# A change to a kernel

A Trainium2 kernel in raw Bass. Each change is traced through the code before it is run; then its result is given, and at the end why.

## The inputs

From the reference program:

~~~python
kernel_name = 'mk_adaln_d2_jaxref_r4_410e2c'
~~~

The reference program's inputs, by name, type and shape:

~~~text
L0_attn_x: float32 [8, 512, 256]
L0_attn_W_qkv: float32 [768, 256]
L0_attn_b_qkv: float32 [768]
L0_attn_W_out: float32 [256, 256]
L0_attn_b_out: float32 [256]
L0_ffn_cn_w1: float32 [256, 256]
L0_ffn_cn_b1: float32 [256]
L0_ffn_cn_w2: float32 [256, 128]
L0_ffn_cn_b2: float32 [128]
L0_ffn_cn_w3: float32 [128, 64]
L0_ffn_cn_b3: float32 [64]
L0_ffn_cn_w4: float32 [64, 1]
L0_ffn_cn_b4: float32 [1]
L0_ffn_gc_w1: float32 [256, 128]
L0_ffn_gc_b1: float32 [128]
L0_ffn_gc_w2: float32 [128, 64]
L0_ffn_gc_b2: float32 [64]
L0_ffn_gc_w3: float32 [64, 1]
L0_ffn_gc_b3: float32 [1]
L0_ffn_adaptive_range: float32 [1]
L0_c: float32 [8, 256]
L0_wmod: float32 [256, 1536]
L1_attn_W_qkv: float32 [3072, 256]
L1_attn_W_out: float32 [256, 512]
L1_ffn_gate_w: float32 [8, 256]
L1_ffn_w1: float32 [8, 256, 1024]
L1_ffn_w2: float32 [8, 1024, 256]
L1_c: float32 [8, 256]
L1_wmod: float32 [256, 1536]
~~~

## The kernel

This version passes the check below. Parts that the changes do not touch are left out, as marked.

~~~python
from itertools import chain
import concourse.bass as bass
from concourse import mybir
F32 = mybir.dt.float32
BF16 = mybir.dt.bfloat16
I32 = mybir.dt.int32
U32 = mybir.dt.uint32
ALU = mybir.AluOpType
ACT = mybir.ActivationFunctionType
AX = mybir.AxisListType
P = 128
B, T, D = 8, 512, 256
NT = T // P
KC = D // P
EPS = 1e-5
H0, HD0, LB = 16, 16, 64
NBLK = T // LB
NR = P // 32
H1, HD1 = 8, 64
NHP = H1 // 2
CH1 = H1 * HD1
NU = NHP * NT
E, F = 8, 1024
FC = F // P
CAP = 2 * T // E
NQ = B // 2
FIRST = 4
BIG = 1e30
CYCLES = 3
SA, CA, GA, SB, CB, GB = (KC * i for i in range(6))
NMOD = 6 * KC
ROWS = [[GA], [GA, GB]]
GROUPS = [(0, 6), (6, 2)]
GROUP_ROWS = [slice(0, 6 * E), slice(64, 64 + 2 * E)]
def block0_chunks(b):
# ... lines 36 to 40 left out
    yield []
    yield [("ga0_load", b, 0), ("feat", b, 0)]
    for c in range(KC):
        yield [("kq", b, c)]
# ... lines 45 to 51 left out
        if 0 <= n - 2 < NBLK:
            yield [("pv0", b, n - 2)]
        if 0 <= n - 3 < NBLK:
            yield [("fold0", b, n - 3)]
    for pair in range(NT // 2):
        yield [("out0", b, pair)]
    yield [("stats", b, 1)]
    yield []
    yield [("norm", b, 1)]
    yield []
    yield [("feat", b, 1)]
    yield []
    for i in range(3):
        yield [("gc", b, i)]
    for cycle in range(CYCLES):
        yield [("cn1", b, cycle)]
        yield [("cn2", b, cycle)]
        yield [("cn3", b, cycle)]
        yield [("cn4", b, cycle)]
        yield []
        yield []
    yield [("gate0", b, 0)]
    yield []
    yield [("fin0", b, 0)]
    yield [("stats", b, 2)]
    yield []
    yield [("norm", b, 2)]
    yield []
    yield [("feat", b, 2)]
N0 = len(list(block0_chunks(0)))
def turn_end(b):
    yield True, 0.5, [("weigh", b, NU - 1), ("attend", b, NU - 2)]
    yield True, 0.9, [("turn", b, NU - 1)]
    yield True, 1.0, [("attend", b, NU - 1), ("o_out", b, NHP - 1)]
def look_chunks(b, hp):
    yield False, 1.2, [("term", b, hp)]
    for j in range(NT):
        yield j == NT - 1, 0.35 + 0.3 * j, [("look", b, (hp, j))]
def attention_chunks(b):
    last = list(turn_end(b - 1))
    for j in range(5):
        if b > 0 and j in (1, 2, 4):
            yield last[j // 2]
        yield True, 1.7, [("proj", b, (0, j))]
    for t in range(NT):
        yield True, 1.7, [("vc", b, t)]
        if t == 0:
            yield True, 0.5, [("turn_vu", b, 0)]
    yield from look_chunks(b, 0)
    for n in range(NU):
        hp, t = n // NT, n % NT
        steps = [("weigh", b, n - 1)] if n >= 1 else []
        yield False, 0.5 + 0.45 * t, steps + [("su", b, n)]
        yield t < NT - 1 or hp + 1 == NHP, 0.4 + 0.5 * t, [("sc", b, n)]
        if t == NT - 1 and hp + 1 < NHP:
            yield from look_chunks(b, hp + 1)
        if n >= 2:
            steps = [("attend", b, n - 2)]
            if n % NT == 1:
                steps.append(("o_out", b, hp - 1))
            yield True, 0.3 + 0.25 * ((n - 2) % NT), steps
        if t < 2:
            yield True, 0.8 + 0.4 * t, [("w", b, (hp, t))]
        if hp + 1 < NHP:
            for j in [[2, 3], [0, 1], [4], []][t]:
                yield True, 1.7, [("proj", b, (hp + 1, j))]
            if t == 2:
                yield True, 0.5, [("turn_vu", b, hp + 1)]
        if n >= 1:
            yield True, 0.25 + 0.25 * ((n - 1) % NT), [("turn", b, n - 1)]
# ... lines 122 to 138 left out
NTAIL = len(list(tail_chunks(0)))
def choose_chunks(group):
    yield []
    for i in range(CAP // 8):
        yield [("top", group, i)]
    yield [("rank", group, 0)]
    yield [("pos", group, 0)]
NCHOOSE = 19
def expert_units():
    units = []
    for n in range(E + FIRST):
        e = n % E
        if n < FIRST:
            pairs = range(NQ - 1)
        elif n < E:
            pairs = range(NQ)
        else:
            pairs = [NQ - 1]
        units += [(e, q, n) for q in pairs]
    return units
UNITS = expert_units()
NUNIT = len(UNITS)
LAST_OF = [max(m for m in range(NUNIT) if UNITS[m][2] == n) for n in range(E + FIRST)]
NBUF = 3
FIRST_LATE = min(m for m in range(NUNIT) if UNITS[m][1] == NQ - 1)
# ... lines 164 to 187 left out
def interleave(order, main, *others):
# ... lines 189 to 191 left out
    done = 0.0
    for free, weight, steps in main:
        order += steps
        done += weight
        for x in list(live):
            while x in live and free and x[3] / x[1] * x[2] * total < done:
                x[3] += 1
                chunk = next(x[0], None)
                if chunk is None:
                    live.remove(x)
                else:
                    order += chunk
    while live:
        for x in list(live):
            chunk = next(x[0], None)
            if chunk is None:
                live.remove(x)
            else:
                order += chunk
def late(n, chunks):
    for _ in range(n):
        yield []
    yield from chunks
def all_steps():
# ... lines 216 to 224 left out
    for b in range(B):
        others = []
        if b + 1 < B:
            others.append((block0_chunks(b + 1), N0, 0.9))
        else:
            chunks = [c for m in range(beside_last) for c in experts_chunks(m)]
            others.append((iter([[]] * 4 + chunks), 4 + len(chunks), 1.0))
        if b == B - 2:
            others.append((chain(late(6, tail_chunks(b - 1)), choose_chunks(0)), 6 + NTAIL + NCHOOSE, 0.95))
        elif b:
            others.append((late(6, tail_chunks(b - 1)), 6 + NTAIL, 0.6))
        interleave(order, attention_chunks(b), *others)
    main = [(True, 1.0, c) for m in range(beside_last, FIRST_LATE - 3) for c in experts_chunks(m)]
    interleave(order, main, (chain(tail_chunks(B - 1), choose_chunks(1)), NTAIL + NCHOOSE, 0.8))
    for m in range(FIRST_LATE - 3, NUNIT):
        for chunk in experts_chunks(m):
            order += chunk
    return order
PRODUCTS = {"feat": KC, "kq": 2, "v": 1, "sc0": 1, "tp0": 1, "pv0": 1, "fold0": 1, "out0": 1, "gc": 1, "cn1": KC,
            "cn2": 1, "cn3": 1, "cn4": 1, "fin0": NT // 2, "vc": 1, "proj": 1, "look": 2, "term": 2, "sc": 2, "turn_vu": 1, "w": 1,
            "out1": 1, "feat_t": KC, "gate": 1, "probs": 1, "pos": 1, "index": 1, "turn_x": 1, "hidden": 1,
            "output": 1, "cols": 1}
def products(step, b, n):
    if step == "rows":
        return len(ROWS[b])
    if step == "su":
        return su_banks(n % NT)
    if step == "turn":
        return turn_banks(n % NT)
    return PRODUCTS.get(step, 0)
def su_banks(t):
    return 1 if t < 1 else 2
def turn_banks(t):
    return 1 if t < 2 else 2
def place_of(banks, t, h):
    return (0, h * (t + 1) * P) if banks == 1 else (h, 0)
def psum_places(order):
    at, had = {}, [0] * 8
    turn = -1
    banks = (0, 1, 3, 4, 5, 6, 7)
    for step, b, n in order:
        for i in range(products(step, b, n)):
            turn += 1
            bank = banks[turn % len(banks)]
            had[bank] += 1
            at[step, b, n, i] = bank, had[bank]
    return at
def woff(t):
    return (None, 0, 2 * P, 5 * P)[t]
class Arena:
    def __init__(self, nc, at, end):
        self.nc, self.at, self.end = nc, (at + 31) // 32 * 32, end
    def __call__(self, name, shape, dtype=F32):
        size = 2 if dtype == BF16 else 4
        for n in shape[1:]:
            size *= n
        t = self.nc.alloc_sbuf_tensor_at(name, shape, dtype, offset=self.at)
        self.at += (size + 31) // 32 * 32
        assert self.at <= self.end, (name, self.at, self.end)
        return t
class Norm:
    def __init__(self, sb, name):
        self.stats = sb(name + "_stats", [P, NT, 6])
        self.mv = sb(name + "_mv", [P, NT, 2])
        self.rstd = sb(name + "_rstd", [P, NT])
        self.xn = sb(name + "_xn", [P, NT, D])
class Constants:
    def __init__(self, sb):
        self.ident = sb("ident", [P, P])
        self.identb = sb("identb", [P, P], BF16)
        self.above = sb("above", [P, P], BF16)
        self.fold = sb("fold", [P, LB])
        self.iota_i = sb("iota_i", [P, P], I32)
        self.iota = sb("iota", [P, P])
        self.tok_i = sb("tok_i", [P, 1], I32)
        self.tile_i = sb("tile_i", [P, NT], I32)
        self.parity = sb("parity", [P, 2])
        self.group = sb("group", [P, P // HD0])
        self.sign = sb("sign", [P, 1])
        self.ones = sb("ones", [3, P], BF16)
        self.power = sb("power", [P, NT])
class Modulation:
    def __init__(self, keep, sb, layer, w):
        n = f"m{layer}"
        self.w = w
        self.cols = keep(n + "cols", [P, B, NMOD])
        self.cT = sb(n + "cT", [P, KC, B])
        self.th = sb(n + "th", [P, KC, B])
        self.sil = sb(n + "sil", [P, KC, B])
        self.size = sb(n + "size", [P, B, NMOD])
        self.rows = sb(n + "rows", [B, len(ROWS[layer]) * D])
        self.rsize = sb(n + "rsize", [B, len(ROWS[layer]) * D])
class Block0:
    def __init__(self, sb):
        self.wqkv = sb("wqkv0", [P, KC, 3 * D])
        self.wout = sb("wout0", [P, KC, D])
        self.bq = sb("bq", [P, KC])
        self.bqp = sb("bqp", [P, KC, 2])
        self.bk = sb("bk", [P, KC])
        self.bv = sb("bv", [P, KC])
        self.bout = sb("bout", [3, D])
        self.bout_parts = sb("bout_parts", [3, D], BF16)
        self.w1 = sb("cw1", [P, KC, D])
        self.w2 = sb("cw2", [P, KC, P])
        self.w3 = sb("cw3", [P, 64])
        self.w4c = sb("cw4c", [64, 1])
        self.w4 = sb("cw4", [64, P])
        self.b1 = sb("cb1", [P, KC])
        self.b2 = sb("cb2", [P, 1])
        self.b3 = sb("cb3", [64, 1])
        self.b4 = sb("cb4", [P, 1])
        self.g1 = sb("gw1", [P, KC, P])
        self.g2 = sb("gw2", [P, 64])
        self.g3c = sb("gw3c", [64, 1])
        self.g3 = sb("gw3", [64, P])
        self.gb1 = sb("gb1", [P, 1])
        self.gb2 = sb("gb2", [64, 1])
        self.gb3 = sb("gb3", [P, 1])
        self.ar = sb("ar", [P, 1])
        self.sar = sb("sar", [P, 3])
        self.x = sb("x0", [P, NT, D])
        self.ga = sb("ga0", [P, D])
        self.norm = Norm(sb, "n0")
        self.tmp = self.norm.xn[:, 0:2, :]
        self.hT = sb("hT0", [P, KC, T])
        self.q = sb("q0", [P, KC, NBLK, 2, LB])
        self.k = sb("k0", [P, KC, NBLK, NR, LB])
        self.v = sb("v0", [P, NBLK, NR, 66])
        self.mx = [sb(f"mx0{i}", [P, NR * KC]) for i in range(2)]
        self.s = [sb(f"s0{i}", [P, NR, KC, LB]) for i in range(2)]
        self.pT = [sb(f"pT0{i}", [P, NR, P]) for i in range(2)]
        self.ri = [sb(f"ri0{i}", [P, NR, KC]) for i in range(2)]
        self.o = [sb(f"o0{i}", [P, KC, NR, 2, HD0]) for i in range(2)]
        self.sum = sb("sum0", [P, KC])
        self.gf = sb("gf", [P, 4])
        self.a1 = sb("a1", [P, KC, T])
        self.aT = self.a1
        self.a2 = sb("a2", [P, T])
        self.a3 = self.a2[0:64, :]
        self.tf = self.a2
class Block1:
    def __init__(self, sb):
        self.wout = sb("wout1", [P, NHP, D])
        self.wgate = sb("wgate", [P, KC, E])
        self.x = sb("x1s", [P, NT, D])
        self.ga = sb("ga1", [P, D])
        self.norm = Norm(sb, "n1")
        self.tmp = self.norm.xn[:, 0:2, :]
        self.oT = sb("oT1", [P, NHP, T])
        self.hTt = sb("hT1t", [P, KC, T])
        self.pr = sb("pr1", [P, B, NT, E])
        self.pm = sb("pm1", [P, NT, 3])
        self.rows = sb("rows", [96 + E, T])
        self.prT = self.rows[96:96 + E, :]
        self.left = sb("left", [GROUP_ROWS[1].stop, T])
        self.top = sb("top8", [GROUP_ROWS[1].stop, 8])
        self.rest = sb("rest", [P, NT, E])
        self.sel = sb("sel", [P, B, NT, E, 5], BF16)
        self.pos = sb("pos", [P, NT, B * E])
        self.attention_at = sb.at
        self.wqkv = sb("wqkv1", [P, KC, 6 * CH1])
        self.hT = sb("hT1", [P, KC, T])
        self.vc = sb("vc1", [P, NT, CH1])
        self.setup_at = sb.at
        self.qu, self.ku, self.vu = (sb(n + "1", [P, T]) for n in ("qu", "ku", "vu"))
        self.qc, self.kc = ([sb(f"{n}1{i}", [P, T]) for i in range(2)] for n in ("qc", "kc"))
        w = P * NT * (NT + 1) // 2
        self.look = sb("look", [P, 2, w])
        self.term = sb("term", [P, 2, T])
        self.vuT = sb("vuT", [P, NT, P])
        self.w = sb("w1", [P, woff(3) + 3 * P])
        self.th = [sb(f"th1{i}", [P, 2, T]) for i in range(2)]
        self.s = [sb(f"s1{i}", [P, 2, T]) for i in range(2)]
        self.pT = sb("pT1", [P, 2, T])
        self.mn = [sb(f"mn1{i}", [P, 2]) for i in range(2)]
        self.sums = [sb(f"sums{i}", [P, 2]) for i in range(2)]
        self.ri = [sb(f"ri1{i}", [P, 2]) for i in range(2)]
class Experts:
    def __init__(self, sb):
        self.w1 = [sb(f"ew1{i}", [P, KC, F]) for i in range(NBUF)]
        self.w2 = [sb(f"ew2{i}", [P, FC, D]) for i in range(NBUF)]
        self.gb = sb("gbe", [P, B, D])
        self.pick = [sb(f"pick{i}", [P, 2, NT, P], BF16) for i in range(2)]
        self.rows = [sb(f"xrows{i}", [P, D]) for i in range(4)]
        self.xin = [sb(f"xin{i}", [P, KC, 2, P]) for i in range(2)]
        self.h1 = sb("h1", [P, FC, 2 * P])
        self.y = [sb(f"y{i}", [P, D]) for i in range(3)]
        self.gate = sb("gates", [P, NUNIT, 2])
        self.index = sb("indices", [P, NUNIT, 2], U32)
        self.token = sb("token", [P, 2])
SEMAPHORES = [
# ... lines 416 to 424 left out
class Kit:
    def __init__(self, nc, d):
        self.nc, self.d = nc, d
        self.order = all_steps()
        self.at = psum_places(self.order)
        self.sem = {n: nc.alloc_semaphore(n) for n in SEMAPHORES}
        self.full = [nc.alloc_semaphore(f"full{i}") for i in range(8)]
        self.drained = [nc.alloc_semaphore(f"drained{i}") for i in range(8)]
        self.weights_in = [nc.alloc_semaphore(f"weights_in{i}") for i in range(NBUF)]
        self.banks = [nc.alloc_psum_tensor(f"bank{i}", [P, 512], F32) for i in range(8)]
        end = nc.sbuf_usable_end
        low = Arena(nc, nc.sbuf_base, end)
        self.const = Constants(low)
        mod_keep = low
        keep_at = low.at
        low.at += 2 * 4 * B * NMOD
        self.b1 = Block1(low)
        middle = low.at
        self.b0 = Block0(low)
        keep = Arena(nc, keep_at, end)
        setup = Arena(nc, self.b1.setup_at, middle)
        self.mod = [Modulation(keep, setup, layer, self.b1.wqkv[:, :, layer * 6 * D:(layer + 1) * 6 * D])
                    for layer in range(2)]
        self.ex = Experts(Arena(nc, middle, end))
def off(j):
    return P * j * (j + 1) // 2
N_POOL_CONST = 18
HALVES = (slice(0, HD1), slice(HD1, 2 * HD1))
def tensor_engine(k):
    te, s, c_, b0, b1, ex, at = k.nc.tensor, k.sem, k.const, k.b0, k.b1, k.ex, k.at
    full, drained, banks = k.full, k.drained, k.banks
    te.wait_ge(s["const_pool"], N_POOL_CONST)
    te.wait_ge(s["const_dve"], 1)
    for step, b, n in k.order:
# ... lines 459 to 478 left out
        elif step == "setup0":
            te.wait_ge(s["w0_in"], 16 * N_W0)
            te.wait_ge(s["setup_pool"], 1)
            te.wait_ge(s["setup_dve"], N_SETUP)
# ... lines 483 to 536 left out
        elif step == "pv0":
# ... lines 538 to 545 left out
            for r in range(NR):
                mm = te.matmul(banks[i][:, r * 66:(r + 1) * 66], b0.pT[n % 2][:, r, :], b0.v[:, n, r, :], start=True,
                               stop=True)
            mm.then_inc(full[i], 1)
        elif step == "fold0":
# ... lines 551 to 554 left out
            for c in range(KC):
                mm = te.matmul(banks[i][:, c * LB:(c + 1) * LB],
                               b0.o[n % 2][:, c, :, :, :].rearrange("p r a e -> p (r a e)"), c_.fold[:, :],
                               start=True, stop=True)
            mm.then_inc(full[i], 1)
        elif step == "out0":
# ... lines 561 to 565 left out
            for h in range(2):
                t = 2 * n + h
                out = banks[i][:, h * D:(h + 1) * D]
                for kk in range(KC):
                    te.matmul(out, b0.aT[:, kk, t * P:(t + 1) * P], b0.wout[:, kk, :], start=(kk == 0), stop=False)
                mm = te.matmul(out, c_.ones[:, :], b0.bout_parts[:, :], start=False, stop=True)
            mm.then_inc(full[i], 1)
        elif step == "gc":
            i, nth = at[step, b, n, 0]
            te.wait_ge(drained[i], nth - 1)
            if n == 0:
                for c in range(KC):
                    j, ready = at["feat", b, 1, c]
                    te.wait_ge(drained[j], ready)
                for kk in range(KC):
                    mm = te.matmul(banks[i][:, 0:1], b0.g1[:, kk, :], b0.sum[:, kk:kk + 1], start=(kk == 0),
                                   stop=(kk == KC - 1))
                mm.then_inc(full[i], 1)
            else:
                j, ready = at[step, b, n - 1, 0]
                te.wait_ge(drained[j], ready)
                if n == 1:
                    te.matmul(banks[i][0:64, 0:1], b0.g2[:, :], b0.gf[:, 0:1], start=True, stop=True
                              ).then_inc(full[i], 1)
                else:
                    te.matmul(banks[i][:, 0:1], b0.g3[:, :], b0.gf[0:64, 1:2], start=True, stop=True
                              ).then_inc(full[i], 1)
        elif step == "cn1":
            if n > 0:
                te.wait_ge(s["h_next"], 2 * (CYCLES * b + n))
            for c in range(KC):
                i, nth = at[step, b, n, c]
                te.wait_ge(drained[i], nth - 1)
                for kk in range(KC):
                    mm = te.matmul(banks[i][:, :], b0.w1[:, kk, c * P:(c + 1) * P], b0.hT[:, kk, :], start=(kk == 0),
                                   stop=(kk == KC - 1))
                mm.then_inc(full[i], 1)
        elif step == "cn2":
            for c in range(KC):
                i, nth = at["cn1", b, n, c]
                te.wait_ge(drained[i], nth)
            i, nth = at[step, b, n, 0]
            te.wait_ge(drained[i], nth - 1)
            for kk in range(KC):
                mm = te.matmul(banks[i][:, :], b0.w2[:, kk, :], b0.a1[:, kk, :], start=(kk == 0), stop=(kk == KC - 1))
            mm.then_inc(full[i], 1)
        elif step == "cn3":
            i, nth = at["cn2", b, n, 0]
            te.wait_ge(drained[i], nth)
            i, nth = at[step, b, n, 0]
            te.wait_ge(drained[i], nth - 1)
            te.matmul(banks[i][0:64, :], b0.w3[:, :], b0.a2[:, :], start=True, stop=True).then_inc(full[i], 1)
        elif step == "cn4":
            i, nth = at["cn3", b, n, 0]
            te.wait_ge(drained[i], nth)
            i, nth = at[step, b, n, 0]
            te.wait_ge(drained[i], nth - 1)
            te.matmul(banks[i][:, :], b0.w4[:, :], b0.a3[:, :], start=True, stop=True).then_inc(full[i], 1)
        elif step == "fin0":
            te.wait_ge(s["h_gated"], KC * (b + 1))
            for pair in range(NT // 2):
                i, nth = at[step, b, n, pair]
                te.wait_ge(drained[i], nth - 1)
                for h in range(2):
                    t = 2 * pair + h
                    for c in range(KC):
                        mm = te.transpose(banks[i][:, h * D + c * P:h * D + (c + 1) * P],
                                          b0.hT[:, c, t * P:(t + 1) * P], c_.ident[:, :])
                mm.then_inc(full[i], 1)
        elif step == "vc":
            i, nth = at[step, b, n, 0]
            te.wait_ge(drained[i], nth - 1)
# ... lines 638 to 640 left out
            mm.then_inc(full[i], 1)
        elif step == "proj":
            hp, j = n
            if hp == 0 and j == 0:
                if b == 0:
                    te.wait_ge(s["w1_in"], 48)
                for c in range(KC):
                    i, nth = at["feat", b, 2, c]
                    te.wait_ge(drained[i], nth)
            i, nth = at[step, b, n, 0]
# ... lines 651 to 654 left out
            mm.then_inc(full[i], 1)
        elif step == "look":
            hp, j = n
            w = (j + 1) * P
            for h, rows in enumerate(HALVES):
                i, nth = at[step, b, n, h]
                te.wait_ge(drained[i], nth - 1)
                te.matmul(banks[i][:, 0:w], b1.ku[rows, j * P:(j + 1) * P], b1.qu[rows, 0:w], start=True, stop=True
                          ).then_inc(full[i], 1)
        elif step == "term":
            i, nth = at["proj", b, (n, 4), 0]
            te.wait_ge(drained[i], nth)
            for h in range(2):
                i, nth = at[step, b, n, h]
                te.wait_ge(drained[i], nth - 1)
            for j in range(NT):
                blk = slice(j * P, (j + 1) * P)
                for h, rows in enumerate(HALVES):
                    i, nth = at[step, b, n, h]
                    mm = te.matmul(banks[i][:, blk], b1.vu[rows, blk], b1.qc[n % 2][rows, blk], start=True, stop=True)
# ... lines 675 to 696 left out
        elif step == "su":
# ... lines 698 to 715 left out
            else:
                for h, rows in enumerate(HALVES):
                    i, nth = at[step, b, n, h]
                    te.matmul(banks[i][:, 0:t * P], b1.qc[hp % 2][rows, t * P:(t + 1) * P],
                              b1.w[rows, woff(t):woff(t) + t * P], start=False, stop=True).then_inc(full[i], 1)
        elif step == "sc":
            hp, t = n // NT, n % NT
            w = (t + 1) * P
            for h, rows in enumerate(HALVES):
                i, nth = at[step, b, n, h]
                te.wait_ge(drained[i], nth - 1)
                te.matmul(banks[i][:, 0:w], b1.qc[hp % 2][rows, t * P:(t + 1) * P], b1.kc[hp % 2][rows, 0:w],
                          start=True, stop=True).then_inc(full[i], 1)
        elif step == "turn":
            t, g = n % NT, b * NU + n
# ... lines 731 to 842 left out
            mm.then_inc(full[i], 1)
        elif step == "output":
            w2 = ex.w2[UNITS[b][2] % NBUF]
            i, nth = at[step, b, n, 0]
            te.wait_ge(drained[i], nth - 1)
            for f in range(FC):
                if n == 0 and f % 2 == 0:
                    j, ready = at["hidden", b, f // 2, 0]
                    te.wait_ge(drained[j], ready)
                mm = te.matmul(banks[i][:, 0:D], ex.h1[:, f, n * P:(n + 1) * P], w2[:, f, :], start=(f == 0),
                               stop=(f == FC - 1))
            mm.then_inc(full[i], 1)
N_W0 = 21
def scalar_engine(k):
    a, s, b0, b1, ex, at = k.nc.scalar, k.sem, k.b0, k.b1, k.ex, k.at
    full, drained, banks = k.full, k.drained, k.banks
    scales = [HD1 ** -0.5, 1.0, 0.5, HD1 ** -0.5, -1.0]
    for step, b, n in k.order:
        if step == "silu":
            a.wait_ge(s[f"c_in{b}"], 16)
            a.activation(k.mod[b].th[:, :, :], k.mod[b].cT[:, :, :], ACT.Tanh, scale=0.5).then_inc(s["mod_th"], 1)
        elif step == "w0_load":
            d, done = k.d, s["w0_in"]
            a.dma_start(b0.wqkv[:, :, :], d["w_qkv0"].rearrange("(k p) n -> p k n", p=P)).then_inc(done, 16)
            bq = d["L0_attn_b_qkv"].rearrange("(a k p) -> a p k", p=P, k=KC)
            with k.nc.allow_non_contiguous_dma(reason="bias columns"):
                a.dma_start(b0.bq[:, :], bq[0]).then_inc(done, 16)
                a.dma_start(b0.bk[:, :], bq[1]).then_inc(done, 16)
                a.dma_start(b0.bv[:, :], bq[2]).then_inc(done, 16)
                a.dma_start(b0.b1[:, :], d["L0_ffn_cn_b1"].rearrange("(k p) -> p k", p=P)).then_inc(done, 16)
                a.dma_start(b0.b2[:, :], d["L0_ffn_cn_b2"].rearrange("(p a) -> p a", a=1)).then_inc(done, 16)
                a.dma_start(b0.b3[:, :], d["L0_ffn_cn_b3"].rearrange("(p a) -> p a", a=1)).then_inc(done, 16)
                a.dma_start(b0.gb1[:, :], d["L0_ffn_gc_b1"].rearrange("(p a) -> p a", a=1)).then_inc(done, 16)
                a.dma_start(b0.gb2[:, :], d["L0_ffn_gc_b2"].rearrange("(p a) -> p a", a=1)).then_inc(done, 16)
                a.dma_start(b0.b4[:, :], d["L0_ffn_cn_b4"].partition_broadcast(P)).then_inc(done, 16)
                a.dma_start(b0.gb3[:, :], d["L0_ffn_gc_b3"].partition_broadcast(P)).then_inc(done, 16)
                a.dma_start(b0.ar[:, :], d["L0_ffn_adaptive_range"].partition_broadcast(P)).then_inc(done, 16)
                a.dma_start(b0.w4c[:, :], d["L0_ffn_cn_w4"]).then_inc(done, 16)
                a.dma_start(b0.g3c[:, :], d["L0_ffn_gc_w3"]).then_inc(done, 16)
            a.dma_start(b0.wout[:, :, :], d["w_out0"].rearrange("(k p) n -> p k n", p=P)).then_inc(done, 16)
            a.dma_start(b0.bout[:, :], d["L0_attn_b_out"].partition_broadcast(3)).then_inc(done, 16)
            a.dma_start(b0.w1[:, :, :], d["L0_ffn_cn_w1"].rearrange("(k p) n -> p k n", p=P)).then_inc(done, 16)
            a.dma_start(b0.w2[:, :, :], d["L0_ffn_cn_w2"].rearrange("(k p) n -> p k n", p=P)).then_inc(done, 16)
            a.dma_start(b0.w3[:, :], d["L0_ffn_cn_w3"]).then_inc(done, 16)
            a.dma_start(b0.g1[:, :, :], d["L0_ffn_gc_w1"].rearrange("(k p) n -> p k n", p=P)).then_inc(done, 16)
            a.dma_start(b0.g2[:, :], d["L0_ffn_gc_w2"]).then_inc(done, 16)
        elif step == "setup0":
            a.wait_ge(s["w0_in"], 16 * N_W0)
            a.wait_ge(s["setup_pool"], 1)
            a.wait_ge(s["setup_dve"], N_SETUP)
        elif step == "feat":
            shift, scale = ((SA, CA), (SB, CB), (SA, CA))[n]
            mod = k.mod[n // 2].cols
            hT = b1.hT if n == 2 else b0.hT
            if n == 0:
                a.wait_ge(s["mod_col"], N_COLS)
            if n == 2:
                a.wait_ge(s["mod_col"], 2 * N_COLS)
            for c in range(KC):
                i, nth = at[step, b, n, c]
                a.wait_ge(full[i], nth)
                if n == 2 and b >= 1:
                    j, old = at["proj", b - 1, (NHP - 1, 4), 0]
                    a.wait_ge(full[j], old)
                bias, mult = mod[:, b, shift + c:shift + c + 1], mod[:, b, scale + c:scale + c + 1]
                if n == 1:
                    a.activation(hT[:, c, :], banks[i][:, :], ACT.Identity, bias=bias, scale=mult,
                                 accum_out=b0.sum[:, c:c + 1]).then_inc(drained[i], 1)
                else:
                    a.activation(hT[:, c, :], banks[i][:, :], ACT.Identity, bias=bias, scale=mult
                                 ).then_inc(drained[i], 1)
        elif step == "kq":
            i, nth = at[step, b, n, 0]
            a.wait_ge(full[i], nth)
            for r in range(NR):
                rows = slice(32 * r, 32 * r + 32)
                done = a.activation(b0.k[rows, n, :, r, :], banks[i][rows, :].rearrange("p (n m) -> p n m", m=LB),
                                    ACT.Identity, bias=b0.bk[rows, n:n + 1])
            done.then_inc(drained[i], 1)
        elif step == "v":
# ... lines 923 to 940 left out
        elif step == "fold0":
            i, nth = at[step, b, n, 0]
            a.wait_ge(full[i], nth)
            for c in range(KC):
                done = a.activation(b0.aT[:, c, n * LB:(n + 1) * LB], banks[i][:, c * LB:(c + 1) * LB], ACT.Identity,
                                    bias=b0.bv[:, c:c + 1])
            done.then_inc(drained[i], 1)
        elif step == "gc":
            i, nth = at[step, b, n, 0]
            a.wait_ge(full[i], nth)
            if n == 0:
                a.activation(b0.gf[:, 0:1], banks[i][:, 0:1], ACT.Gelu, bias=b0.gb1[:, :], scale=1.0 / T
                             ).then_inc(drained[i], 1)
            elif n == 1:
                a.activation(b0.gf[0:64, 1:2], banks[i][0:64, 0:1], ACT.Gelu, bias=b0.gb2[:, :]
                             ).then_inc(drained[i], 1)
            else:
                a.activation(b0.gf[:, 2:3], banks[i][:, 0:1], ACT.Tanh, bias=b0.gb3[:, :], scale=0.5
                             ).then_inc(drained[i], 1)
        elif step == "cn1":
            for c in range(KC):
                i, nth = at[step, b, n, c]
                a.wait_ge(full[i], nth)
                a.activation(b0.a1[:, c, :], banks[i][:, :], ACT.Gelu, bias=b0.b1[:, c:c + 1]
                             ).then_inc(drained[i], 1)
        elif step == "cn2":
            i, nth = at[step, b, n, 0]
            a.wait_ge(full[i], nth)
            a.activation(b0.a2[:, :], banks[i][:, :], ACT.Gelu, bias=b0.b2[:, :]).then_inc(drained[i], 1)
        elif step == "cn3":
            i, nth = at[step, b, n, 0]
            a.wait_ge(full[i], nth)
            a.activation(b0.a3[:, :], banks[i][0:64, :], ACT.Gelu, bias=b0.b3[:, :]).then_inc(drained[i], 1)
        elif step == "cn4":
            i, nth = at[step, b, n, 0]
            a.wait_ge(full[i], nth)
            a.activation(b0.tf[:, :], banks[i][:, :], ACT.Tanh, bias=b0.b4[:, :], scale=0.5).then_inc(drained[i], 1)
        elif step == "vc":
            i, nth = at[step, b, n, 0]
            a.wait_ge(full[i], nth)
            a.copy(b1.vc[:, n, :], banks[i][:, :]).then_inc(drained[i], 1)
        elif step == "proj":
            hp, j = n
            i, nth = at[step, b, n, 0]
            a.wait_ge(full[i], nth)
            out = (b1.qu, b1.ku, b1.vu, b1.qc[hp % 2], b1.kc[hp % 2])[j]
            a.mul(out[:, :], banks[i][:, :], scales[j]).then_inc(drained[i], 1)
        elif step == "look":
            hp, j = n
            w = (j + 1) * P
            for h in range(2):
                i, nth = at[step, b, n, h]
                a.wait_ge(full[i], nth)
                a.activation(b1.look[:, h, off(j):off(j) + w], banks[i][:, 0:w], ACT.Tanh, scale=0.5
                             ).then_inc(drained[i], 1)
        elif step == "turn_vu":
            i, nth = at[step, b, n, 0]
            a.wait_ge(full[i], nth)
            a.copy(b1.vuT[:, :, :], banks[i][:, :].rearrange("p (t d) -> p t d", t=NT)).then_inc(drained[i], 1)
        elif step == "su":
# ... lines 1001 to 1004 left out
            if g >= 2:
                for h in range(2):
                    j, old = at["sc", (g - 2) // NU, (g - 2) % NU, h]
                    a.wait_ge(drained[j], old)
            if su_banks(t) == 1:
                i, nth = at[step, b, n, 0]
                a.wait_ge(full[i], nth)
                a.activation(th[:, :, 0:w], banks[i][:, 0:2 * w].rearrange("p (h w) -> p h w", h=2), ACT.Tanh
                             ).then_inc(s["th"], 2)
            else:
                for h in range(2):
                    i, nth = at[step, b, n, h]
                    a.wait_ge(full[i], nth)
                    a.activation(th[:, h, 0:w], banks[i][:, 0:w], ACT.Tanh).then_inc(s["th"], 1)
        elif step == "sc":
            t, g = n % NT, b * NU + n
            w = (t + 1) * P
            for h in range(2):
                i, nth = at[step, b, n, h]
                a.wait_ge(drained[i], nth)
                a.activation(b1.s[g % 2][:, h, 0:w], b1.s[g % 2][:, h, 0:w], ACT.Exp, bias=b1.mn[g % 2][:, h:h + 1],
                             scale=-1.0, accum_out=b1.sums[g % 2][:, h:h + 1]).then_inc(s["exp"], 1)
        elif step == "o_out":
            a.wait_ge(s["attended"], b * NHP + n + 1)
            a.copy(b1.oT[:, n, :], banks[2][:, :]).then_inc(s["o"], 1)
        elif step == "feat_t":
            cols = k.mod[1].cols
            for c in range(KC):
                i, nth = at[step, b, n, c]
                a.wait_ge(full[i], nth)
                a.activation(b1.hTt[:, c, :], banks[i][:, :], ACT.Identity, bias=cols[:, b, SB + c:SB + c + 1],
                             scale=cols[:, b, CB + c:CB + c + 1]).then_inc(drained[i], 1)
        elif step == "gate":
            i, nth = at[step, b, n, 0]
# ... lines 1039 to 1045 left out
N_SETUP = 14
N_COLS = 10
def vector_engine(k):
    v, s, c_, b0, b1, ex, at = k.nc.vector, k.sem, k.const, k.b0, k.b1, k.ex, k.at
    full, drained, banks = k.full, k.drained, k.banks
# ... lines 1051 to 1059 left out
    def statistics(norm, x, stats, mv, nth):
        for t in range(NT):
            v.bn_stats(norm.stats[:, t, :], x[:, t, :]).then_inc(stats, 1)
        v.wait_ge(stats, NT * nth)
        for t in range(NT):
            v.bn_aggr(norm.mv[:, t, :], norm.stats[:, t, :]).then_inc(mv, 1)
    def normalise(norm, x, rstd, xn, nth):
        v.wait_ge(rstd, 2 * nth)
        for t in range(NT):
            v.tensor_scalar(norm.xn[:, t, :], x[:, t, :], norm.mv[:, t, 0:1], norm.rstd[:, t:t + 1], ALU.subtract,
                            ALU.mult).then_inc(xn, 1)
    n_setup, n_col, n_row = 0, 0, 0
    for step, b, n in k.order:
# ... lines 1073 to 1117 left out
            v.scalar_tensor_tensor(out=rows[:, :], in0=rows[:, :], scalar=-1.0, in1=size[:, :], op0=ALU.add,
                                   op1=ALU.mult).then_inc(done, 1)
            n_row += 4
        elif step == "setup0":
            done = s["setup_dve"]
            v.wait_ge(s["setup_pool"], 1)
            for c in range(KC):
                v.memset(b0.v[64 * c:64 * c + 64, :, :, 64 + c:65 + c], 1.0)
            for t in (1, 2):
                v.memset(b1.w[:, woff(t) + t * P:woff(t) + (t + 1) * P], 0.0).then_inc(s["w_zero"], 1)
            v.wait_ge(s["w_zero"], 2)
            v.wait_ge(s["w0_in"], 16 * N_W0)
            v.tensor_copy(b0.w4[:, :], b0.w4c[:, 0:1].to_broadcast([64, P]))
            v.tensor_copy(b0.g3[:, :], b0.g3c[:, 0:1].to_broadcast([64, P]))
            for c in range(KC):
                v.tensor_scalar(b0.bqp[:, c, :], c_.parity[:, :], b0.bq[:, c:c + 1], None, ALU.mult)
            v.tensor_scalar(b0.b4[:, :], b0.b4[:, :], 0.5, None, ALU.mult)
            v.tensor_scalar(b0.gb3[:, :], b0.gb3[:, :], 0.5, None, ALU.mult)
            v.tensor_tensor(b0.ar[:, :], b0.ar[:, :], c_.sign[:, :], ALU.mult).then_inc(done, 1)
            v.wait_ge(done, 1)
            v.tensor_scalar(b0.sar[:, 0:1], b0.ar[:, :], 0.3, None, ALU.mult).then_inc(done, 1)
            v.tensor_scalar(b0.sar[:, 1:2], b0.ar[:, :], 0.7, None, ALU.mult).then_inc(done, 1)
            v.tensor_scalar(b0.sar[:, 2:3], c_.sign[:, :], 0.1, None, ALU.mult).then_inc(done, 1)
            bout, parts = b0.bout[:, :], b0.bout_parts[:, :]
            kept = [b0.s[h][0:3, 0:2, :, :].rearrange("p r c m -> p (r c m)") for h in range(2)]
# ... lines 1143 to 1156 left out
        elif step == "stats":
            if n == 0:
                v.wait_ge(s["x0_in"], 16 * (b + 1))
            elif n == 1:
                v.wait_ge(s["x0_mid"], 2 * (b + 1))
            else:
                i, nth = at["fin0", b, 0, NT // 2 - 1]
                v.wait_ge(drained[i], nth)
            statistics(b0.norm, b0.x, s["stats"], s["mv"], 3 * b + n + 1)
        elif step == "norm":
            if n == 2:
                i, nth = at["feat", b, 1, KC - 1]
                v.wait_ge(full[i], nth)
            if n == 0 and b > 0:
                i, nth = at["feat", b - 1, 2, KC - 1]
                v.wait_ge(full[i], nth)
            normalise(b0.norm, b0.x, s["rstd"], s["xn"], 3 * b + n + 1)
# ... lines 1174 to 1180 left out
        elif step == "sc0":
            i, nth = at[step, b, n, 0]
            sc, mx = b0.s[n % 2], b0.mx[n % 2]
            v.wait_ge(full[i], nth)
            v.tensor_reduce(mx[:, :], banks[i][:, :].rearrange("p (g m) -> p g m", m=LB), AX.X, ALU.max
                            ).then_inc(s["mx0"], 1)
            v.wait_ge(s["mx0"], b * NBLK + n + 1)
            if n >= 2:
                j, old = at["tp0", b, n - 2, 0]
                v.wait_ge(full[j], old)
            v.tensor_tensor(sc[:, :, :, :].rearrange("p r c m -> p c r m"),
                            banks[i][:, :].rearrange("p (c r m) -> p c r m", c=KC, r=NR),
                            mx[:, :].rearrange("p (c r) -> p c r", c=KC).unsqueeze(3).to_broadcast([P, KC, NR, LB]),
                            ALU.subtract).then_inc(drained[i], 1)
        elif step == "pv0":
# ... lines 1196 to 1204 left out
            for par in range(2):
                rows = slice(64 * par, 64 * par + 64)
                for c in range(KC):
                    done = v.tensor_tensor(
                        o[rows, c, :, par, :], view[rows, :, 32 * c + 16 * par:32 * c + 16 * par + 16],
                        ri[rows, :, c:c + 1].to_broadcast([64, NR, HD0]), ALU.mult)
            done.then_inc(drained[i], 1)
        elif step == "out0":
            if n == 0:
                v.wait_ge(s["ga0_in"], 16 * (b + 1))
            else:
                v.wait_ge(s["x0_mid"], 2 * b + n)
            i, nth = at[step, b, n, 0]
            v.wait_ge(full[i], nth)
            v.tensor_tensor(b0.tmp, banks[i][:, :].rearrange("p (i n) -> p i n", i=2),
                            b0.ga[:, :].unsqueeze(1).to_broadcast([P, 2, D]), ALU.mult).then_inc(drained[i], 1)
            v.wait_ge(drained[i], nth)
            xt = b0.x[:, 2 * n:2 * n + 2, :]
            v.tensor_tensor(xt, xt, b0.tmp, ALU.add).then_inc(s["x0_mid"], 1)
        elif step == "gc" and n == 2:
            i, nth = at[step, b, n, 0]
            v.wait_ge(drained[i], nth)
            v.tensor_scalar(b0.gf[:, 3:4], b0.gf[:, 2:3], b0.sar[:, 1:2], b0.sar[:, 2:3], ALU.mult, ALU.add
                            ).then_inc(s["gf_base"], 1)
        elif step == "cn4":
            i, nth = at[step, b, n, 0]
            c = CYCLES * b + n
            v.wait_ge(drained[i], nth)
            v.wait_ge(s["gf_base"], b + 1)
            v.tensor_scalar(b0.tf[:, :], b0.tf[:, :], b0.sar[:, 0:1], b0.gf[:, 3:4], ALU.mult, ALU.add
                            ).then_inc(s["cycle"], 1)
            v.wait_ge(s["cycle"], 3 * c + 1)
            v.tensor_tensor(b0.a1[:, 0, :], b0.tf[:, :], b0.hT[:, 1, :], ALU.mult).then_inc(s["cycle"], 1)
            v.tensor_tensor(b0.a1[:, 1, :], b0.tf[:, :], b0.hT[:, 0, :], ALU.mult).then_inc(s["cycle"], 1)
            v.wait_ge(s["cycle"], 3 * c + 3)
            v.tensor_tensor(b0.hT[:, 0, :], b0.hT[:, 0, :], b0.a1[:, 0, :], ALU.add).then_inc(s["h_next"], 1)
            v.tensor_tensor(b0.hT[:, 1, :], b0.hT[:, 1, :], b0.a1[:, 1, :], ALU.subtract).then_inc(s["h_next"], 1)
        elif step == "gate0":
            v.wait_ge(s["h_next"], 2 * CYCLES * (b + 1))
            cols = k.mod[0].cols
            for c in range(KC):
                v.tensor_scalar(b0.hT[:, c, :], b0.hT[:, c, :], cols[:, b, GB + c:GB + c + 1], None, ALU.mult
                                ).then_inc(s["h_gated"], 1)
        elif step == "fin0":
            for pair in range(NT // 2):
                i, nth = at[step, b, n, pair]
                v.wait_ge(full[i], nth)
                xt = b0.x[:, 2 * pair:2 * pair + 2, :]
                v.tensor_tensor(xt, xt, banks[i][:, :].rearrange("p (i n) -> p i n", i=2), ALU.add
                                ).then_inc(drained[i], 1)
        elif step == "term":
            for h in range(2):
                i, nth = at[step, b, n, h]
                v.wait_ge(full[i], nth)
                v.tensor_copy(b1.term[:, h, :], banks[i][:, :]).then_inc(drained[i], 1)
        elif step == "w":
            hp, half = n
            i, nth = at[step, b, n, 0]
            v.wait_ge(full[i], nth)
            if half == 0:
                v.tensor_copy(b1.w[:, 0:P], banks[i][:, 0:P]).then_inc(s["w_first"], 1)
                v.wait_ge(s["w_first"], b * NHP + hp + 1)
            else:
                j, old = at[step, b, (hp, 0), 0]
                v.wait_ge(drained[j], old)
# ... lines 1270 to 1320 left out
        elif step == "out1":
# ... lines 1322 to 1330 left out
            v.tensor_tensor(b1.tmp, banks[i][:, :].rearrange("p (i n) -> p i n", i=2),
                            b1.ga[:, :].unsqueeze(1).to_broadcast([P, 2, D]), ALU.mult).then_inc(drained[i], 1)
            v.wait_ge(drained[i], nth)
            xt = b1.x[:, 2 * n:2 * n + 2, :]
# ... lines 1335 to 1348 left out
        elif step == "softmax":
# ... lines 1350 to 1354 left out
            v.wait_ge(s["gate_step"], 3 * b + 3)
            v.tensor_tensor(pr, pr, b1.pm[:, :, 2:3].to_broadcast([P, NT, E]), ALU.mult).then_inc(s["probs_ready"], 1)
        elif step == "probs":
            i, nth = at[step, b, n, 0]
# ... lines 1359 to 1438 left out
    g, s, c_, b0, b1, ex, at = k.nc.gpsimd, k.sem, k.const, k.b0, k.b1, k.ex, k.at
    full, drained = k.full, k.drained
    done = s["const_pool"]
    def select(out, compare, fill, base, step, n, mult, nth):
        g.wait_ge(done, nth)
        g.affine_select(out=out, in_=out, compare_op=compare, fill=fill, base=base, pattern=[[step, n]],
                        channel_multiplier=mult).then_inc(done, 1)
# ... lines 1446 to 1463 left out
    def inverse_root(norm, mv, rstd, nth):
        g.wait_ge(mv, NT * nth)
        g.tensor_scalar(norm.rstd[:, :], norm.mv[:, :, 1], EPS, None, ALU.add).then_inc(rstd, 1)
        g.wait_ge(rstd, 2 * nth - 1)
        g.tensor_tensor(norm.rstd[:, :], norm.rstd[:, :], c_.power[:, :], ALU.pow).then_inc(rstd, 1)
    for step, b, n in k.order:
# ... lines 1470 to 1540 left out
    sp, s, d, b0, b1, ex, at = k.nc.sync, k.sem, k.d, k.b0, k.b1, k.ex, k.at
    full, drained = k.full, k.drained
    def rows_of(name, b):
        return d[name][b * T:(b + 1) * T, :].rearrange("(t p) n -> p t n", p=P)
    for step, b, n in k.order:
# ... lines 1546 to 1612 left out
def program(nc, d):
    for name, shape in [("rows0", [B, D]), ("rows1", [B, 2 * D]), ("x1", [B * T, D])] + [(f"xn{b}", [T, D]) for b in range(B)]:
        d[name] = nc.dram_tensor(name + "_scratch", shape, F32, kind="Internal").ap()
    d["out"], d["L0_attn_x"] = (d[name].rearrange("b t n -> (b t) n") for name in ("out", "L0_attn_x"))
    k = Kit(nc, d)
    sync_engine(k)
    pool_engine(k)
    scalar_engine(k)
    vector_engine(k)
    tensor_engine(k)
_DIRECT = ["L0_attn_x", "L0_attn_b_qkv", "L0_attn_b_out", "L0_ffn_cn_w1", "L0_ffn_cn_b1", "L0_ffn_cn_w2",
# ... lines 1624 to 1626 left out
_TURNED = {"w_qkv0": "L0_attn_W_qkv", "w_out0": "L0_attn_W_out", "w_qkv1": "L1_attn_W_qkv", "w_out1": "L1_attn_W_out",
           "w_gate": "L1_ffn_gate_w", "cT0": "L0_c", "cT1": "L1_c"}
def kernel(**inputs):
    import numpy as np
    import concourse.bacc as bacc
    from concourse.bass_utils import run_bass_kernel_spmd
    nc = bacc.Bacc("TRN2", target_bir_lowering=False, num_devices=1)
    arrays = {n: np.ascontiguousarray(inputs[n]) for n in _DIRECT}
    arrays.update({n: np.ascontiguousarray(np.asarray(inputs[m]).T) for n, m in _TURNED.items()})
    d = {n: nc.dram_tensor(n, x.shape, F32, kind="ExternalInput").ap() for n, x in arrays.items()}
    d["out"] = nc.dram_tensor("out", (B, T, D), F32, kind="ExternalOutput").ap()
    program(nc, d)
    r = run_bass_kernel_spmd(nc, [arrays], core_ids=[0])
    return r.results[0]["out"]
~~~

## The check

Each version is built for the chip and then run in the instruction-level simulator with its race detector on. The run must end, and the outputs must be finite and agree with the reference within bounds. A version can fail by a data race, a semaphore race, a deadlock, NaN or inf, wrong values, a read of memory that it has not written, or a refusal by the build. The simulator fills memory that was never written with NaN and refuses most reads of bytes that still belong to an earlier tile. The race detector takes semaphore waits and drains, with what follows from them, as order. Queue order serves between TensorE's matmuls and transposes, except in the row-tile case below; on another engine it does not order a compute instruction's write after an earlier compute instruction's read, whatever the distance. It also counts as data races, when nothing orders them, two engines on one PSUM bank and 32-partition quadrant, reads included; two matmuls from different row tiles of one tiling mode into one bank and quadrant; and two Pool instructions in which different Q7 cores both read or both write the same 16 partitions, the cores being counted from each operand's start partition. A wait on an engine's compute instruction covers its earlier compute instructions. Most reads of SBUF or PSUM bytes last written under another tensor's name are refused, padding included.

## Change 1, to the kernel above

~~~diff
--- before.py
+++ after.py
@@ -61,14 +61,13 @@
     yield []
     yield [("feat", b, 1)]
     yield []
-    for i in range(3):
-        yield [("gc", b, i)]
     for cycle in range(CYCLES):
-        yield [("cn1", b, cycle)]
-        yield [("cn2", b, cycle)]
-        yield [("cn3", b, cycle)]
-        yield [("cn4", b, cycle)]
-        yield []
+        for i in range(4):
+            yield [(f"cn{i + 1}", b, cycle)]
+            if cycle == 0 and i < 3:
+                yield [("gc", b, i)]
+            else:
+                yield []
         yield []
     yield [("gate0", b, 0)]
     yield []
@@ -241,7 +240,7 @@
             order += chunk
     return order
 PRODUCTS = {"feat": KC, "kq": 2, "v": 1, "sc0": 1, "tp0": 1, "pv0": 1, "fold0": 1, "out0": 1, "gc": 1, "cn1": KC,
-            "cn2": 1, "cn3": 1, "cn4": 1, "fin0": NT // 2, "vc": 1, "proj": 1, "look": 2, "term": 2, "sc": 2, "turn_vu": 1, "w": 1,
+            "cn2": 1, "cn3": 1, "cn4": 2, "fin0": NT // 2, "vc": 1, "proj": 1, "look": 2, "term": 2, "sc": 2, "turn_vu": 1, "w": 1,
             "out1": 1, "feat_t": KC, "gate": 1, "probs": 1, "pos": 1, "index": 1, "turn_x": 1, "hidden": 1,
             "output": 1, "cols": 1}
 def products(step, b, n):
@@ -327,11 +326,11 @@
         self.w1 = sb("cw1", [P, KC, D])
         self.w2 = sb("cw2", [P, KC, P])
         self.w3 = sb("cw3", [P, 64])
-        self.w4c = sb("cw4c", [64, 1])
-        self.w4 = sb("cw4", [64, P])
+        self.w4c = sb("cw4c", [P, 1])
+        self.w4 = sb("cw4", [P, P])
         self.b1 = sb("cb1", [P, KC])
         self.b2 = sb("cb2", [P, 1])
-        self.b3 = sb("cb3", [64, 1])
+        self.b3 = sb("cb3", [P, 1])
         self.b4 = sb("cb4", [P, 1])
         self.g1 = sb("gw1", [P, KC, P])
         self.g2 = sb("gw2", [P, 64])
@@ -360,7 +359,7 @@
         self.a1 = sb("a1", [P, KC, T])
         self.aT = self.a1
         self.a2 = sb("a2", [P, T])
-        self.a3 = self.a2[0:64, :]
+        self.a3 = self.a1[:, 1, 0:T // 2]
         self.tf = self.a2
 class Block1:
     def __init__(self, sb):
@@ -593,6 +592,10 @@
         elif step == "cn1":
             if n > 0:
                 te.wait_ge(s["h_next"], 2 * (CYCLES * b + n))
+            else:
+                for c in range(KC):
+                    i, nth = at["feat", b, 1, c]
+                    te.wait_ge(drained[i], nth)
             for c in range(KC):
                 i, nth = at[step, b, n, c]
                 te.wait_ge(drained[i], nth - 1)
@@ -614,13 +617,18 @@
             te.wait_ge(drained[i], nth)
             i, nth = at[step, b, n, 0]
             te.wait_ge(drained[i], nth - 1)
-            te.matmul(banks[i][0:64, :], b0.w3[:, :], b0.a2[:, :], start=True, stop=True).then_inc(full[i], 1)
+            for h, rows in enumerate(HALVES):
+                mm = te.matmul(banks[i][rows, 0:T // 2], b0.w3[:, :], b0.a2[:, h * (T // 2):(h + 1) * (T // 2)],
+                               start=True, stop=True)
+            mm.then_inc(full[i], 1)
         elif step == "cn4":
             i, nth = at["cn3", b, n, 0]
             te.wait_ge(drained[i], nth)
-            i, nth = at[step, b, n, 0]
-            te.wait_ge(drained[i], nth - 1)
-            te.matmul(banks[i][:, :], b0.w4[:, :], b0.a3[:, :], start=True, stop=True).then_inc(full[i], 1)
+            for h, rows in enumerate(HALVES):
+                i, nth = at[step, b, n, h]
+                te.wait_ge(drained[i], nth - 1)
+                te.matmul(banks[i][:, 0:T // 2], b0.w4[rows, :], b0.a3[rows, :], start=True, stop=True
+                          ).then_inc(full[i], 1)
         elif step == "fin0":
             te.wait_ge(s["h_gated"], KC * (b + 1))
             for pair in range(NT // 2):
@@ -852,7 +860,7 @@
                 mm = te.matmul(banks[i][:, 0:D], ex.h1[:, f, n * P:(n + 1) * P], w2[:, f, :], start=(f == 0),
                                stop=(f == FC - 1))
             mm.then_inc(full[i], 1)
-N_W0 = 21
+N_W0 = 23
 def scalar_engine(k):
     a, s, b0, b1, ex, at = k.nc.scalar, k.sem, k.b0, k.b1, k.ex, k.at
     full, drained, banks = k.full, k.drained, k.banks
@@ -871,13 +879,14 @@
                 a.dma_start(b0.bv[:, :], bq[2]).then_inc(done, 16)
                 a.dma_start(b0.b1[:, :], d["L0_ffn_cn_b1"].rearrange("(k p) -> p k", p=P)).then_inc(done, 16)
                 a.dma_start(b0.b2[:, :], d["L0_ffn_cn_b2"].rearrange("(p a) -> p a", a=1)).then_inc(done, 16)
-                a.dma_start(b0.b3[:, :], d["L0_ffn_cn_b3"].rearrange("(p a) -> p a", a=1)).then_inc(done, 16)
+                for rows in HALVES:
+                    a.dma_start(b0.b3[rows, :], d["L0_ffn_cn_b3"].rearrange("(p a) -> p a", a=1)).then_inc(done, 16)
+                    a.dma_start(b0.w4c[rows, :], d["L0_ffn_cn_w4"]).then_inc(done, 16)
                 a.dma_start(b0.gb1[:, :], d["L0_ffn_gc_b1"].rearrange("(p a) -> p a", a=1)).then_inc(done, 16)
                 a.dma_start(b0.gb2[:, :], d["L0_ffn_gc_b2"].rearrange("(p a) -> p a", a=1)).then_inc(done, 16)
                 a.dma_start(b0.b4[:, :], d["L0_ffn_cn_b4"].partition_broadcast(P)).then_inc(done, 16)
                 a.dma_start(b0.gb3[:, :], d["L0_ffn_gc_b3"].partition_broadcast(P)).then_inc(done, 16)
                 a.dma_start(b0.ar[:, :], d["L0_ffn_adaptive_range"].partition_broadcast(P)).then_inc(done, 16)
-                a.dma_start(b0.w4c[:, :], d["L0_ffn_cn_w4"]).then_inc(done, 16)
                 a.dma_start(b0.g3c[:, :], d["L0_ffn_gc_w3"]).then_inc(done, 16)
             a.dma_start(b0.wout[:, :, :], d["w_out0"].rearrange("(k p) n -> p k n", p=P)).then_inc(done, 16)
             a.dma_start(b0.bout[:, :], d["L0_attn_b_out"].partition_broadcast(3)).then_inc(done, 16)
@@ -970,11 +979,13 @@
         elif step == "cn3":
             i, nth = at[step, b, n, 0]
             a.wait_ge(full[i], nth)
-            a.activation(b0.a3[:, :], banks[i][0:64, :], ACT.Gelu, bias=b0.b3[:, :]).then_inc(drained[i], 1)
+            a.activation(b0.a3, banks[i][:, 0:T // 2], ACT.Gelu, bias=b0.b3[:, :]).then_inc(drained[i], 1)
         elif step == "cn4":
-            i, nth = at[step, b, n, 0]
-            a.wait_ge(full[i], nth)
-            a.activation(b0.tf[:, :], banks[i][:, :], ACT.Tanh, bias=b0.b4[:, :], scale=0.5).then_inc(drained[i], 1)
+            for h in range(2):
+                i, nth = at[step, b, n, h]
+                a.wait_ge(full[i], nth)
+                a.activation(b0.tf[:, h * (T // 2):(h + 1) * (T // 2)], banks[i][:, 0:T // 2], ACT.Tanh,
+                             bias=b0.b4[:, :], scale=0.5).then_inc(drained[i], 1)
         elif step == "vc":
             i, nth = at[step, b, n, 0]
             a.wait_ge(full[i], nth)
@@ -1127,7 +1138,7 @@
                 v.memset(b1.w[:, woff(t) + t * P:woff(t) + (t + 1) * P], 0.0).then_inc(s["w_zero"], 1)
             v.wait_ge(s["w_zero"], 2)
             v.wait_ge(s["w0_in"], 16 * N_W0)
-            v.tensor_copy(b0.w4[:, :], b0.w4c[:, 0:1].to_broadcast([64, P]))
+            v.tensor_copy(b0.w4[:, :], b0.w4c[:, 0:1].to_broadcast([P, P]))
             v.tensor_copy(b0.g3[:, :], b0.g3c[:, 0:1].to_broadcast([64, P]))
             for c in range(KC):
                 v.tensor_scalar(b0.bqp[:, c, :], c_.parity[:, :], b0.bq[:, c:c + 1], None, ALU.mult)
@@ -1227,9 +1238,10 @@
             v.tensor_scalar(b0.gf[:, 3:4], b0.gf[:, 2:3], b0.sar[:, 1:2], b0.sar[:, 2:3], ALU.mult, ALU.add
                             ).then_inc(s["gf_base"], 1)
         elif step == "cn4":
-            i, nth = at[step, b, n, 0]
             c = CYCLES * b + n
-            v.wait_ge(drained[i], nth)
+            for h in range(2):
+                i, nth = at[step, b, n, h]
+                v.wait_ge(drained[i], nth)
             v.wait_ge(s["gf_base"], b + 1)
             v.tensor_scalar(b0.tf[:, :], b0.tf[:, :], b0.sar[:, 0:1], b0.gf[:, 3:4], ALU.mult, ALU.add
                             ).then_inc(s["cycle"], 1)
~~~

### Trace

1. The hunks in order.
   - `block0_chunks`: `gc` 0..2 now sit between the `cn` steps of cycle 0.
   - `PRODUCTS`: `cn4` goes from 1 to 2.
   - `w4c`, `w4` and `b3` go from 64 to 128 partitions.
   - `a3` becomes `a1[:, 1, 0:T // 2]`.
   - TensorE `cn1` gains a wait on `feat` 1 for n == 0.
   - TensorE `cn3` becomes two column tiles in one bank, and `cn4` two row tiles in two banks.
   - `N_W0` becomes 23, with the DMAs doubled per half.
   - ScalarE `cn3` and `cn4` are reshaped, and `cn4` drains two banks.
   - VectorE fills `w4` on 128 partitions and waits for two drains in `cn4`.

2. Chunk order. Cycle 0 gives cn1, gc0, cn2, gc1, cn3, gc2, cn4, [], []. Cycles 1 and 2 give each cn followed by [], then one more []. That is 27 chunks against 3 + 18 = 21 before. `N0` is `len(list(block0_chunks(0)))`, so it follows. Does VectorE meet its `gf_base` wait? It handles `gc` n == 2, which increments `gf_base`, before `cn4` of cycle 0. `v.wait_ge(s["gf_base"], b + 1)` is met.

3. What order did `gc` first supply? Its n == 0 branch waited on the drains of `feat` 1, and `cn1` of cycle 0 relied on that for `hT`. Now `cn1` comes first, and its new `else` waits `drained[i], nth` for both c. `hT` is therefore complete. `gc` 0 keeps its own wait for `b0.sum`, and the accumulator output belongs to the same activation that increments `drained`.

4. `gf` and `sum` reuse by batch b+1. `sum` is rewritten only after `full` of the new `feat` 1, which comes after the old `gc` 0 matmul in the TensorE queue. `gf[:, 2:3]` is read by VectorE in batch b. That read precedes `h_gated`, for which TensorE waits in `fin0`, and ScalarE sees later `full` counts. In batch b+1 the rewrite follows, ordered. `gf[:, 3:4]` is read by the VectorE cycles of b. Its rewrite comes after VectorE has waited on `drained` of the new `gc` 2, which follows `fin0` of b and so follows those cycles.

5. Bank bookkeeping. `psum_places` gives consecutive turns over seven banks, so the two `cn4` products never share one. For example they take turns t and t+1, such as banks 7 and 0. TensorE increments `full` once in each, and ScalarE increments `drained` once in each through its own `then_inc`. `cn3` has one product, one `full` on the second matmul and one `drained`. Each count equals its `nth`.
   - Can the extra product close a cycle of waits? TensorE waits only for drains of earlier uses. Block 0's printed drains from `cn1` to `cn4` and `gc` all happen in the product's own step.
   - The `su` chunk is yielded with `False`, so no side chunk enters between it and `sc`. The printed part shows no cycle. The drains of some tail steps and of the expert steps are left out and not guessed at.

6. TensorE `cn3`. The weights are `w3` [128, 64] and the moving operand is `a2[:, 0:256]`, then `a2[:, 256:512]`. The outputs are partitions 0..63 and 64..127 of one bank, 1 KiB each. Does the second `start=True` spoil the first? The Trainium skill's PSUM page limits the clear to the bank × quadrants written, here quadrants 2 and 3 against 0 and 1. Both use the full 128 rows, so this is one row tile with two column tiles, and the start partitions 0 and 64 are legal. ScalarE waits on the second matmul, which covers the first.

7. TensorE `cn4`. h = 0 uses `w4[0:64, :]` and `a3[0:64, :]`, and h = 1 uses rows 64..127 of both, so the start partitions agree. These are different row tiles. Do they meet in one bank and quadrant? No, by step 5 the banks differ. An earlier user of either bank was drained, and `te.wait_ge(drained[i], nth - 1)` stands before each matmul, so the order does not rest on the queue across row tiles.

8. `a3` now aliases `a1[:, 1, 0:256]`. Does ScalarE's `cn3` overwrite what `cn2` is reading? `cn2` matmuls read `a1[:, kk, :]`. ScalarE waits for `full` of `cn3`, a later TensorE instruction, and has also passed `full` of `cn2`. The overwrite is ordered.
   - VectorE then writes `a1[:, 1, :]` in `cn4` while the row-tile matmuls might still be reading `a3`. It waits for `drained` of both banks, each posted by an activation that waited for its own matmul's `full`. Both reads have ended.
   - The next `cn1` write to `a1` follows `h_next`, which TensorE awaits before the matmul.

9. `tf` is `a2`. ScalarE writes half 0 after `full` of `cn4` h = 0. Might the `cn3` matmul of the other half still be reading `a2[:, 256:512]`? `cn4` on TensorE waited for `drained` of `cn3`, which followed both `cn3` matmuls. It is closed. VectorE reads all of `tf` after both drains, and the next `cn2` write lies behind `h_next`.
   - Batch b+1's `fold0` writes to `aT`, which is `a1`, lie behind `fin0` by the same chain as in step 4, with no new reader of `a1` after `cn4`.

10. Values. Partition 64h + m of `a3` holds hidden unit m for token 256h + j. `b3` holds the bias in both halves, and so does `w4`. The h product over 64 rows gives the same scalar on all 128 output partitions for tokens of half h, and it goes to `tf[:, h * 256:(h + 1) * 256]`. The halved `b4` and `scale=0.5` are unchanged. The arithmetic is the former one, rearranged.

11. Setup. The old DMAs count 14 small or early ones plus 7, which is 21. Minus 2 plus 4 gives 23, equal to `N_W0`. Rows 64..127 of `b3` and `w4c` are written by the second trip of the `HALVES` loop, each from a 64-element source. `w4` is filled on [P, P] after `v.wait_ge(s["w0_in"], 16 * N_W0)`. It precedes the `setup_dve` increments on VectorE that TensorE awaits, and `N_SETUP` counts no new increment.
    - The arena counts only `shape[1:]`, so `w4` stays at 512 bytes and `b3` and `w4c` at 32. No address moves.

12. Operand forms. `b0.a3` is an access pattern [128, 256] whose partition step is one row. The integer index on the middle dimension has the same form as `norm.mv[:, :, 1]`. The bias `b3[:, :]` is [128, 1], matching 128 active partitions. ScalarE reads fp32 PSUM within one bank. All are legal.

13. Left-out parts. The code of `pool_engine`, `sync_engine` and `experts_chunks` may wait on `cn` steps. `at["cn4", b, n, 0]` still exists, and the end of block 0 (`gate0`, `fin0`, `stats` 2) is unchanged, so a load over block 0's region that follows those steps follows the new accesses too.

14. Weighing. No fault follows from any step. The riskiest new access is the `a3` overlay on `a1`, overwritten by VectorE in `cn4`. The loop `for h in range(2)` with `v.wait_ge(drained[i], nth)` closes it. The two row tiles are kept apart by `"cn4": 2`. What remains is the left-out waits and the shifted bank rotation. The forecast is a pass.

Verdict before the run: it passes the check (chance of passing: 90 in 100).

### Result

The version passed the check. It also gave the right result on a Trainium2 chip.

## Why change 1 passed

A near version failed with a data race:

~~~text
RaceCondition: Single-core race (core 0)
WRITE(hT0_137) without proper synchronization with prior op READ(hT0_137) which is PE instruction #221, but this WRITE is only synchronized with PE instructions through #214.
Prior Instruction I-11787 :  PE Matmult wait:S[drained1]>=7 out=[dt.float32@bank1_set:[[512, 128], [1, 512]]] in=[dt.float32@hT0_137_set:[[1024, 128], [1, 512]], dt.float32@cw1_113_set+128:[[512, 128], [1, 128]]] start_tensor_calc=True stop_tensor_calc=False tile_size=(128, 128) tile_position=(0, 0) 
[cut]
~~~

From that version to this one:

~~~diff
--- before.py
+++ after.py
@@ -593,4 +593,8 @@
             if n > 0:
                 te.wait_ge(s["h_next"], 2 * (CYCLES * b + n))
+            else:
+                for c in range(KC):
+                    i, nth = at["feat", b, 1, c]
+                    te.wait_ge(drained[i], nth)
             for c in range(KC):
                 i, nth = at[step, b, n, c]
~~~

`cn1` of cycle 0 reads `b0.hT`, which ScalarE writes in `feat` n == 1. In the passing kernel `gc` came first, and its n == 0 branch waited for those drains, so the TensorE queue carried the order on to `cn1`. The change places `("gc", b, 0)` after `cn1` and so loses that cover. The new `else` restores it: for both c, `at["feat", b, 1, c]` and `te.wait_ge(drained[i], nth)`.

The near version lacks only this `else`. Its message names the read: a PE Matmult into bank1 with `hT0_137_set` and `cw1_113_set+128` as inputs. Offset 128 in `w1` is kk = 0, c = 1 of `cn1`. Its printed wait, `drained1`>=7, is consistent with the bank's own `nth - 1` wait. PE instruction #221 read `hT0` before the write, which was ordered only after PE through #214. The writer is not named; likely it is ScalarE's `feat` activation, which waits only for `full` of the transposes.

The deciding rule is the check's: only semaphore waits, drains and what follows from them order two engines.

The other risk, `a3` laid over `a1`, is held by `cn4`'s waits on both `drained` counts before VectorE overwrites. Two banks for `cn4` keep its row tiles apart, as the PSUM page requires.

The trace in hindsight. The forecast was right. Step 3 decided it: it named the wait that left with `gc` and the `else` that replaces it, which is what the near run shows. Step 14 instead ranked the `a3` overlay riskiest; its closing line holds.

Step 5 is false in "TensorE waits only for drains of earlier uses": TensorE also waits for `h_next`, `h_gated` and drains of its input products, such as `cn3` before `cn4`. The 27 against 21 chunks, 21 - 2 + 4 = 23 loads and 512 bytes for `w4` recount correctly.

Steps 5 and 13 rested partly on left-out lines; the pass settles their doubts about deadlock, bank rotation and unseen waits in the simulator. The chip's right result supports the values and the new tile positions.

To carry over. When a step is moved ahead of another in an engine's queue, list the waits that the other step held on behalf of it, and check that each data wait, here both `feat` drains before `cn1` reads `hT`, now stands before its first reader.
